# A change to a kernel

A Trainium2 kernel in Tile for eight cores. Each change is traced through the code before it is run; then its result is given, and at the end why.

## The inputs

From the reference program:

~~~python
kernel_name = 'mk_vit_tower_d1_tok_img256_r4_304ad4'
~~~

The reference program's inputs, by name, type and shape, before any split over the cores:

~~~text
x: bfloat16 [4, 64, 64, 64]
L0_tok_conv1_w: bfloat16 [16, 64]
L0_tok_conv1_b: bfloat16 [16]
L0_tok_bn_gamma: bfloat16 [16]
L0_tok_bn_beta: bfloat16 [16]
L0_tok_bn_mean: bfloat16 [16]
L0_tok_bn_var: bfloat16 [16]
L0_tok_conv2_w: bfloat16 [9, 16]
L0_tok_conv2_b: bfloat16 [9]
L0_attn_Wq: bfloat16 [64, 64]
L0_attn_bq: bfloat16 [64]
L0_attn_Wk: bfloat16 [64, 64]
L0_attn_bk: bfloat16 [64]
L0_attn_Wv: bfloat16 [64, 64]
L0_attn_bv: bfloat16 [64]
L0_ffn_router_w: bfloat16 [32, 64]
L0_ffn_router_b: bfloat16 [32]
L0_ffn_W1: bfloat16 [32, 64, 16]
L0_ffn_b1: bfloat16 [32, 16]
L0_ffn_W2: bfloat16 [32, 16, 64]
L0_ffn_b2: bfloat16 [32, 64]
~~~

## The kernel

This version passes the check below.

~~~python
import numpy as np
import ml_dtypes
import concourse.bass as bass
from concourse import mybir
from concourse.libnrt import (
    PhysicalAddress,
    get_dma_mask_from_physical,
    logical_to_physical_core_id,
)
BF = mybir.dt.bfloat16
F32 = mybir.dt.float32
I32 = mybir.dt.int32
AF = mybir.ActivationFunctionType
OP = mybir.AluOpType
AX = mybir.AxisListType.X
ET = mybir.EngineType
BIG = 1e30
S4_LIMIT = (56.0 / 8.0) ** 4
G0_LIMIT = 14.0 ** 2
EPS = 1e-5
NP = 30
LAG = 2
def input_shard_spec():
    return {"x": (("core_a", "core_b"), None, None, None)}
def _consts():
    p = np.arange(128)
    ident = (p[:, None] == p[None, :]).astype(np.float32)
    def shift(d):
        m = np.zeros((128, 128), np.float32)
        for a in range(128):
            b = a + d
            if 0 <= b < 128 and a // 64 == b // 64:
                m[a, b] = 1.0
        return m
    expand = np.zeros((128, 512), np.float32)
    for e in range(32):
        expand[64 + e, e * 16:(e + 1) * 16] = -BIG
        expand[96 + e, e * 16:(e + 1) * 16] = 1.0
    later = np.zeros((128, 512 + 128), np.float32)
    for e in range(32):
        later[96 + e, (e + 1) * 16:512] = -BIG
        later[96 + e, 512 + e] = 1.0
        later[96 + e, 512 + e + 1:544] = -BIG
        later[64 + e, 512 + e] = -BIG
    c = np.concatenate([ident, shift(-1), shift(1), expand, later], axis=1)
    return c.astype(ml_dtypes.bfloat16)
def kernel(tc, ins, outs):
    nc = tc.nc
    out = outs[0]
    x = ins["x"]
    cf_d = nc.inline_tensor(np.tile(np.eye(32, dtype=np.float32), (1, 4)), name="cf32")
    cb_d = nc.inline_tensor(_consts(), name="cbf")
    stage = nc.dram_tensor("stage", [16 * 8 * 2 * 4096], BF)
    pools = [
        tc.tile_pool(name="sb", bufs=1),
        tc.tile_pool(name="wk", bufs=2),
        tc.tile_pool(name="ps", bufs=2, space=bass.MemoryType.PSUM),
    ]
    sb, wk, ps = [p.__enter__() for p in pools]
    def T(name, shape, dt=BF):
        return sb.tile(shape, dt, name=name)
    xC = T("xC", [64, 64, 64])
    xB = T("xB", [128, 16, 64])
    c1T = T("c1T", [64, 32])
    w2s = T("w2s", [9, 17])
    bn = T("bn", [32, 5])
    rp = T("rp", [32, 128], F32)
    cb = T("cb", [128, 1536])
    wqk = T("wqk", [64, 2, 64])
    bq = T("bq", [64, 1])
    wv = T("wv", [128, 64])
    bvb = T("bvb", [128, 64])
    rwT = T("rwT", [64, 32])
    rbb = T("rbb", [128, 32])
    W1x = T("W1x", [128, 640])
    b1b = T("b1b", [128, 512])
    W2s = T("W2s", [128, 5, 64])
    eps = T("eps", [128, 1], F32)
    junk = T("junk", [128, 512])
    c2w = T("c2w", [9, 4, 32])
    wdT = T("wdT", [128, 9, 68])
    ones = T("ones", [128, 1], F32)
    dum = T("dum", [128, 1], F32)
    mhalf = T("mhalf", [128, 4], F32)
    nc.vector.memset(bn[:, 0:1], 1.0)
    nc.vector.memset(bn[:, 1:2], 0.0)
    nc.vector.memset(bn[:, 2:3], 1.0)
    nc.gpsimd.memset(bn[:, 3:5], 0.0)
    nc.gpsimd.memset(W2s[:, 4, :], 0.0)
    nc.vector.memset(c1T[:], 0.0)
    nc.vector.memset(eps[:], EPS)
    nc.vector.memset(junk[:], 0.0)
    def bnv(i):
        return bn[0:16, i:i + 1]
    def bsrc(k):
        return ins["L0_tok_" + k].rearrange("(o z) -> o z", z=1)
    xf = x[0]
    nc.sync.dma_start(xC[:, 0:32, :], xf[:, 0:32, :])
    nc.scalar.dma_start(xC[:, 32:64, :], xf[:, 32:64, :])
    nc.gpsimd.dma_start(rp[:], cf_d[:, :])
    nc.gpsimd.dma_start(bnv(3), bsrc("conv1_b"))
    nc.sync.dma_start(c1T[:, 0:16], ins["L0_tok_conv1_w"].rearrange("o c -> c o"))
    nc.scalar.dma_start(bnv(0), bsrc("bn_var"))
    nc.gpsimd.dma_start(bnv(4), bsrc("bn_mean"))
    nc.sync.dma_start(bnv(1), bsrc("bn_gamma"))
    nc.scalar.dma_start(w2s[:, 0:16], ins["L0_tok_conv2_w"][:, :])
    nc.gpsimd.dma_start(bnv(2), bsrc("bn_beta"))
    pid = nc.sync.partition_id()
    half = nc.sync.snap(pid % 2)
    for a in range(2):
        nc.sync.dma_start(
            xB[a * 64:(a + 1) * 64, :, :],
            xf[bass.ds(half * 32 + a * 16, 16), :, :].rearrange("t h w -> h t w"),
        )
    nc.scalar.dma_start(w2s[:, 16:17], ins["L0_tok_conv2_b"].rearrange("(k z) -> k z", z=1))
    nc.gpsimd.dma_start(cb[:, 0:384], cb_d[:, 0:384])
    nc.sync.dma_start(wqk[:, 0, :], ins["L0_attn_Wq"][:, :])
    nc.sync.dma_start(wqk[:, 1, :], ins["L0_attn_Wk"][:, :])
    nc.gpsimd.dma_start(bq[:], ins["L0_attn_bq"].rearrange("(o z) -> o z", z=1))
    for z in range(2):
        nc.gpsimd.dma_start(wv[64 * z:64 * z + 64, :], ins["L0_attn_Wv"][:, :])
    nc.sync.dma_start(bvb[:], ins["L0_attn_bv"].rearrange("(z k) -> z k", z=1).to_broadcast([128, 64]))
    nc.sync.dma_start(rwT[:], ins["L0_ffn_router_w"].rearrange("e d -> d e"))
    nc.sync.dma_start(rbb[:], ins["L0_ffn_router_b"].rearrange("(z k) -> z k", z=1).to_broadcast([128, 32]))
    nc.sync.dma_start(cb[64:128, 384:1536], cb_d[64:128, 384:1536])
    nc.sync.dma_start(W1x[0:64, 0:512].rearrange("d (e h) -> d e h", h=16), ins["L0_ffn_W1"].rearrange("e d h -> d e h"))
    nc.sync.dma_start(b1b[96:128, :], ins["L0_ffn_b1"].rearrange("(z e) h -> z (e h)", z=1).to_broadcast([32, 512]))
    nc.sync.dma_start(W2s[:, 0:4, :], ins["L0_ffn_W2"].rearrange("(j e) h d -> (e h) j d", j=4))
    nc.sync.dma_start(W2s[0:32, 4, :], ins["L0_ffn_b2"][:, :])
    ident = cb[:, 0:128]
    sh_m = {-1: cb[:, 128:256], 0: cb[:, 0:128], 1: cb[:, 256:384]}
    nc.scalar.activation(dum[:], eps[:], AF.Sqrt)
    nc.gpsimd.memset(mhalf[:], -0.5)
    nc.vector.memset(c2w[:], 0.0)
    nc.vector.memset(wdT[:], 0.0)
    nc.vector.memset(ones[:], 1.0)
    nc.gpsimd.memset(W1x[0:64, 512:640], 0.0)
    def warm(n):
        j_ps = ps.tile([128, 512], F32, name="j_ps", tag="m")
        for _ in range(n):
            nc.tensor.matmul(j_ps[:], junk[:, 0:128], junk[:], start=True, stop=True)
    manual = tc.manual_schedule(engines={ET.PE, ET.Activation, ET.DVE})
    manual.__enter__()
    warm(7)
    sd = T("sd", [32, 1], F32)
    nc.scalar.activation(sd[:], bn[:, 0:1], AF.Sqrt, bias=eps[0:32])
    dmn = T("dmn", [32, 1], F32)
    nc.vector.tensor_tensor(dmn[:], bn[:, 3:4], bn[:, 4:5], OP.subtract)
    sb2 = T("sb2", [32, 2], F32)
    nc.vector.reciprocal(sd[:], sd[:])
    nc.vector.tensor_tensor(sb2[:, 0:1], bn[:, 1:2], sd[:], OP.mult)
    nc.vector.scalar_tensor_tensor(sb2[:, 1:2], dmn[:], sb2[:, 0:1], bn[:, 2:3], OP.mult, OP.add)
    sbp = ps.tile([128, 2], F32, name="sbp", tag="m")
    nc.tensor.matmul(sbp[:], rp[:], sb2[:], start=True, stop=True)
    sbr = T("sbr", [128, 2], F32)
    nc.vector.tensor_copy(sbr[:], sbp[:])
    y_sb = T("y_sb", [128, 16, 2, 64])
    for hh in range(2):
        y_ps = ps.tile([128, 16, 32], F32, name="y_ps", tag="o")
        for g in range(4):
            nc.tensor.matmul(
                y_ps[32 * g:32 * g + 32].rearrange("p w h -> p (w h)"),
                c1T[:],
                xC[:, hh * 32:hh * 32 + 32, 16 * g:16 * g + 16].rearrange("c h w -> c w h"),
                start=True, stop=True, tile_position=(0, 32 * g),
            )
        nc.scalar.activation(
            y_sb[:, :, 0, hh * 32:hh * 32 + 32], y_ps[:],
            AF.Relu, bias=sbr[:, 1:2], scale=sbr[:, 0:1],
        )
        nc.vector.tensor_copy(y_sb[:, :, 1, hh * 32:hh * 32 + 32], y_sb[:, :, 0, hh * 32:hh * 32 + 32])
    nc.vector.tensor_copy(
        c2w[:, :, 0:17], w2s[:].rearrange("k (g o) -> k g o", g=1).to_broadcast([9, 4, 17]))
    w_ps = ps.tile([128, 16], BF, name="w_ps", tag="m")
    nc.tensor.transpose(w_ps[:, 0:9], c2w[:].rearrange("k g o -> k (g o)"), ident[0:9, 0:9])
    c2T = T("c2T", [128, 9])
    nc.vector.tensor_copy(c2T[:], w_ps[:, 0:9])
    wd_ps = [ps.tile([128, 2, 512], F32, name="wd_ps", tag="S") for _ in range(2)]
    for wl in range(16):
        for g in range(4):
            nc.tensor.matmul(
                wd_ps[g // 2][:, g % 2, wl * 9:wl * 9 + 9],
                y_sb[32 * g:32 * g + 17, wl, :, :].rearrange("p a h -> p (a h)"),
                c2T[32 * g:32 * g + 17, :],
                start=True, stop=True, tile_position=(32 * g, 0),
            )
    wdT4 = wdT[:].rearrange("p (i j) w -> p j i w", j=3)
    for gp in range(2):
        src = wd_ps[gp][:, :, 0:144].rearrange("p g (w i j) -> p j i g w", i=3, j=3)
        for j in range(3):
            s0 = 2 + 32 * gp + j - 1
            args = (wdT4[:, j, :, s0:s0 + 32].rearrange("p i (g w) -> p i g w", w=16), src[:, j])
            if (j + gp) % 2:
                nc.scalar.copy(*args)
            else:
                nc.vector.tensor_copy(*args)
    wdS = T("wdS", [128, 2, 204])
    for q, i in enumerate((0, 2)):
        sh_ps = ps.tile([128, 204], F32, name="sh_ps", tag="m")
        nc.tensor.matmul(sh_ps[:], sh_m[i - 1], wdT[:, 3 * i:3 * i + 3, :].rearrange("p a w -> p (a w)"), start=True, stop=True)
        nc.scalar.copy(wdS[:, q, :], sh_ps[:])
    def wslice(i, j):
        if i == 1:
            return wdT[:, 3 + j:4 + j, 2:66]
        return wdS[:, i // 2, j * 68 + 2:j * 68 + 66].rearrange("p (a w) -> p a w", a=1)
    wT = T("wT", [64, 2, 2, 64])
    AA = T("AA", [128, 128])
    AT = T("AT", [64, 64])
    g08 = T("g08", [128, 1], F32)
    nrm = T("nrm", [64, 2], F32)
    fli = T("fli", [1, 1], I32)
    def weights():
        tq = ps.tile([64, 2, 64], BF, name="tq", tag="m")
        for z in range(2):
            nc.tensor.transpose(tq[:, z, :], wqk[:, z, :], ident[0:64, 0:64])
        for z in range(2):
            nc.scalar.copy(wT[:, :, z, :], tq[:])
        wq2 = wT[:, 0, :, :].rearrange("p a d -> p (a d)")
        wk2 = wT[:, 1, :, :].rearrange("p a d -> p (a d)")
        a_ps = ps.tile([128, 260], F32, name="a_ps", tag="m")
        nc.tensor.matmul(a_ps[:, 0:128], wq2, wk2, start=True, stop=True)
        nc.tensor.matmul(a_ps[:, 192:193], wk2, bq[:], start=True, stop=True)
        nc.tensor.matmul(a_ps[0:64, 128:192], wT[:, 1, 0, :], wT[:, 0, 0, :], start=True, stop=True)
        nc.scalar.copy(AA[:], a_ps[:, 0:128])
        nc.scalar.activation(g08[:], a_ps[:, 192:193], AF.Copy, scale=0.125)
        nc.scalar.copy(AT[:], a_ps[0:64, 128:192])
        n_ps = ps.tile([64, 64], F32, name="n_ps", tag="m")
        nc.tensor.matmul(n_ps[:], AT[:], AT[:], start=True, stop=True)
        nsq = T("nsq", [64, 64], F32)
        nc.scalar.activation(nsq[:], n_ps[:], AF.Square, accum_out=nrm[:, 0:1])
        nc.scalar.activation(nrm[:, 1:2], g08[0:64], AF.Square, scale=8.0)
        f_ps = ps.tile([1, 2], F32, name="f_ps", tag="m")
        nc.tensor.matmul(f_ps[:], ones[0:64], nrm[:], start=True, stop=True)
        f_sb = T("f_sb", [1, 2], F32)
        nc.scalar.copy(f_sb[:], f_ps[:])
        return f_sb
    def flags(f_ps):
        flf = T("flf", [1, 2], F32)
        nc.vector.tensor_scalar(flf[:, 0:1], f_ps[:, 0:1], S4_LIMIT, None, OP.is_gt)
        nc.vector.tensor_scalar(flf[:, 1:2], f_ps[:, 1:2], G0_LIMIT, None, OP.is_gt)
        nc.vector.tensor_tensor(fli[:], flf[:, 0:1], flf[:, 1:2], OP.max)
    xh = T("xh", [128, 16, 64])
    xr = T("xr", [128, 16, 64])
    cc_cm = tc.collective(
        replica_groups=[list(range(8))],
        shared_outs=[xr[:], stage[:]],
        sems=7,
    )
    cc = cc_cm.__enter__()
    def route(arm, r):
        node = arm.node_id_4 & 1
        base = arm.logical - arm.logical % 8
        ph = logical_to_physical_core_id(base + r, node, trn_type="TRN2")
        pa = PhysicalAddress.from_phys(ph)
        return pa, get_dma_mask_from_physical(arm.pa.phys, ph)
    def send(hf):
        sl = slice(hf * 8, hf * 8 + 8)
        for arm in tc.SwitchCoreId([ET.Pool], n=256):
            pa, mask = route(arm, (arm.logical % 8) ^ 1)
            cc.remote_dma(
                xr[:, sl, :], xh[:, sl, :], remote_sem=cc.sems[hf],
                pid=pa.pnc, routing_id=pa.rid, dma_engine_mask=mask,
            )
    def recv(hf):
        sl = slice(hf * 8, hf * 8 + 8)
        for arm in tc.SwitchCoreId([ET.Pool], n=256):
            pa, mask = route(arm, (arm.logical % 8) ^ 1)
            cc.wait_inc(cc.sems[hf], bin(mask).count("1"), acquire=[xr[:, sl, :]])
    CH = [(0, 4), (4, 4), (8, 4), (12, 2), (14, 2)]
    outv = out.rearrange("b (k a t h) w -> (b k a) t (h w)", k=2, a=2, t=16)
    y_all = T("y_all", [128, 16, 64])
    def gather(c):
        t0, nt = CH[c]
        tsl = slice(t0, t0 + nt)
        st = stage[t0 * 65536:(t0 + nt) * 65536].rearrange("(r a t h w) -> r a t h w", r=8, a=2, t=nt, w=64)
        for arm in tc.SwitchCoreId([ET.Pool, ET.SP], n=256):
            r = arm.logical % 8
            if r == 0:
                inc = 0
                for q in range(1, 8):
                    node = arm.node_id_4 & 1
                    base = arm.logical - arm.logical % 8
                    pq = logical_to_physical_core_id(base + q, node, trn_type="TRN2")
                    inc += bin(get_dma_mask_from_physical(pq, arm.pa.phys)).count("1")
                for a in range(2):
                    nc.sync.dma_start(
                        outv[a, tsl, :].rearrange("t (h w) -> h t w", w=64),
                        y_all[64 * a:64 * a + 64, tsl, :],
                    )
                cc.wait_inc(cc.sems[2 + c], inc, acquire=[stage[t0 * 65536:(t0 + nt) * 65536]])
                nc.sync.dma_start(
                    outv[2:16, tsl, :].rearrange("r t e -> r (t e)"),
                    st[1:8].rearrange("r a t h w -> (r a) (t h w)"),
                )
            else:
                pa, mask = route(arm, 0)
                cc.remote_dma(
                    st[r].rearrange("a t h w -> a h t w"),
                    y_all[:, tsl, :], remote_sem=cc.sems[2 + c],
                    pid=pa.pnc, routing_id=pa.rid, dma_engine_mask=mask,
                )
    hres = T("hres", [128, 16, 64], F32)
    xT = T("xT", [128, 16, 128])
    Va = T("Va", [128, 32, 65])
    G = T("G", [128, 16, 128])
    osb = T("osb", [128, 16, 65], F32)
    nc.gpsimd.memset(Va[:, :, 64:65], 1.0)
    nc.gpsimd.memset(osb[:], 0.0)
    def bc(ap, n, m=64):
        return ap.rearrange("p (t z) -> p t z", z=1).to_broadcast([128, n, m])
    def values(hf, base):
        k0 = base // 2 + 4 * hf
        vp = [ps.tile([128, 4, 64], F32, name="vp", tag="m") for _ in range(2)]
        for k in range(4):
            for r in range(2):
                rs = slice(64 * r, 64 * r + 64)
                nc.tensor.matmul(vp[r][:, k, :], xT[rs, k0 + k, :], wv[rs, :], start=True, stop=True, tile_position=(64 * r, 0))
        Vv = Va[:, 2 * k0:2 * k0 + 8, 0:64].rearrange("p (k r) d -> p r k d", r=2)
        for r in range(2):
            nc.vector.tensor_tensor(
                Vv[:, r], vp[r][:],
                bvb[:].rearrange("p (a d) -> p a d", a=1).to_broadcast([128, 4, 64]), OP.add)
    def queries(hf, c, act):
        gp = [ps.tile([128, 2, 128], F32, name="gp", tag="m") for _ in range(2)]
        t0 = 8 * hf + 4 * c
        Gv = G[:, t0:t0 + 4, :].rearrange("p (k r) q -> p r k q", r=2)
        k0 = t0 // 2
        for r in range(2):
            rs = slice(64 * r, 64 * r + 64)
            nc.tensor.matmul(
                gp[r][:].rearrange("p k q -> p (k q)"), AA[rs, :],
                xT[rs, k0:k0 + 2, :].rearrange("p k q -> p (k q)"), start=True, stop=True, tile_position=(64 * r, 0))
        for r in range(2):
            args = (Gv[:, r], gp[r][:])
            if act and r == 0:
                nc.scalar.activation(*args, AF.Identity, bias=g08[:], scale=0.125)
            else:
                nc.vector.tensor_scalar(*args, 0.125, g08[:], OP.mult, OP.add)
    ORDER = [(1, 1), (1, 0), (0, 1), (0, 0), (2, 1), (2, 0), (1, 2), (0, 2), (2, 2)]
    POOL = ((1, 2), (2, 2))
    def products(hf, which, prs):
        t0 = hf * 8
        for i, j in ORDER:
            if ((i, j) in POOL) != which:
                continue
            pr = prs[(i, j)] = wk.tile([128, 8, 64], BF, name="pr", bufs=18)
            eng = nc.gpsimd if which else nc.vector
            eng.tensor_tensor(pr[:], xB[:, t0:t0 + 8, :], wslice(i, j).to_broadcast([128, 8, 64]), OP.mult)
            yield
    def accumulate(prs):
        h_ps = ps.tile([128, 8, 64], F32, name="h_ps", tag="o")
        for _ in accumulate_steps(prs, h_ps):
            pass
        return h_ps
    def accumulate_steps(prs, h_ps):
        for n, (i, j) in enumerate(ORDER):
            lo, hi = (0, 64) if j == 1 else ((0, 63) if j == 0 else (1, 64))
            ol = lo - (j - 1)
            nc.tensor.matmul(
                h_ps[:, :, ol:ol + hi - lo], sh_m[1 - i], prs[(i, j)][:, :, lo:hi],
                start=(n == 0), stop=(n == 8), skip_group_check=True,
            )
            yield
    def centre(h_ps, n):
        nmu = wk.tile([128, n], F32, name="nmu")
        nc.vector.tensor_reduce(nmu[:], h_ps, AX, OP.add)
        nc.vector.tensor_scalar(nmu[:], nmu[:], -1.0 / 64, None, OP.mult)
        xc = wk.tile([128, n, 64], BF, name="xc")
        nc.vector.tensor_tensor(xc[:], h_ps, bc(nmu[:], n), OP.add)
        return xc
    P = {}
    o_t = {}
    def qk(c, u):
        t0, nt = CH[c]
        m = 4 // nt
        s = ps.tile([128, 2, 512], F32, name="s", tag="S")
        for k in range(m):
            for r in range(2):
                rs = slice(64 * r, 64 * r + 64)
                nc.tensor.matmul(
                    s[:, r, k * 512 // m:(k + 1) * 512 // m], xT[rs, u * m + k, :],
                    G[rs, t0:t0 + nt, :].rearrange("p t q -> p (t q)"), start=True, stop=True, tile_position=(64 * r, 0))
        p = wk.tile([128, 2, 512], BF, name="p", bufs=NP)
        nc.scalar.activation(p[:], s[:], AF.Exp)
        P[(c, u)] = p
    def pv(c, u, start, stop):
        t0, nt = CH[c]
        m = 4 // nt
        if start:
            o_t[c] = [ps.tile([128, nt, 65], F32, name="o_ps", tag="o") for _ in range(2)]
        p = P.pop((c, u))
        for k in range(m):
            for z in range(2):
                for t in range(nt):
                    for r in range(2):
                        rs = slice(64 * r, 64 * r + 64)
                        q0 = (k * nt + t) * 128
                        nc.tensor.matmul(
                            o_t[c][r][:, t, :], p[rs, z, q0:q0 + 128], Va[rs, 2 * (u * m + k) + z, :],
                            start=(start and k == 0 and z == 0 and t == 0), stop=(stop and k == m - 1 and z == 1),
                            tile_position=(64 * r, 0), skip_group_check=True)
    def bias1():
        nc.gpsimd.tensor_copy(W1x[64:96, 0:512], cb[64:96, 384:896])
        nc.gpsimd.tensor_copy(W1x[64:128, 512:640], cb[64:128, 1408:1536])
        nc.gpsimd.tensor_tensor(W1x[96:128, 0:512], b1b[96:128, :], cb[96:128, 384:896], OP.mult)
        nc.gpsimd.tensor_tensor(W1x[96:128, 0:512], W1x[96:128, 0:512], cb[96:128, 896:1408], OP.add)
    def collect(c):
        t0, nt = CH[c]
        o = osb[:, t0:t0 + nt, :]
        for r in range(2):
            nc.vector.tensor_tensor(o, o, o_t[c][r][:], OP.add)
    def ffn(c, last):
        t0, nt = CH[c]
        tsl = slice(t0, t0 + nt)
        o = osb[:, tsl, :]
        li = wk.tile([128, nt], F32, name="li")
        nc.vector.reciprocal(li[:], o[:, :, 64])
        h2 = wk.tile([128, nt, 64], F32, name="h2")
        nmu = wk.tile([128, nt], F32, name="nmu2")
        for t in range(nt):
            nc.vector.scalar_tensor_tensor(
                h2[:, t, :], o[:, t, 0:64], li[:, t:t + 1], hres[:, t0 + t, :], OP.mult, OP.add, accum_out=nmu[:, t:t + 1])
        nc.vector.tensor_scalar(nmu[:], nmu[:], -1.0 / 64, None, OP.mult)
        xc = wk.tile([128, nt, 64], BF, name="xc2")
        nc.vector.tensor_tensor(xc[:], h2[:], bc(nmu[:], nt), OP.add)
        sq = wk.tile([128, nt, 64], F32, name="sq2")
        var = wk.tile([128, nt], F32, name="var2")
        std = wk.tile([128, nt], F32, name="std")
        rs = wk.tile([128, nt], F32, name="rs2")
        if not last:
            yield
            yield
        X2 = wk.tile([128, nt, 128], BF, name="X2")
        tp = ps.tile([64, nt, 128], BF, name="tp2", tag="m")
        for t in range(nt):
            nc.tensor.transpose(tp[:, t, :], xc[:, t, :], ident)
        if last:
            nc.scalar.activation(sq[:], xc[:], AF.Square)
            nc.vector.tensor_reduce(var[:], sq[:], AX, OP.add)
            nc.scalar.copy(X2[0:64], tp[:])
            nc.scalar.activation(std[:], var[:], AF.Sqrt, bias=eps[:], scale=1.0 / 64)
        else:
            nc.gpsimd.tensor_tensor(sq[:], xc[:], xc[:], OP.mult)
            nc.vector.tensor_copy(X2[0:64], tp[:])
            yield
            nc.vector.tensor_reduce(var[:], sq[:], AX, OP.add)
            nc.gpsimd.tensor_scalar(var[:], var[:], 1.0 / 64, EPS, OP.mult, OP.add)
            nc.gpsimd.tensor_tensor(rs[:], var[:], mhalf[:, 0:nt], OP.pow)
            yield
            yield
            nc.vector.tensor_tensor(std[:], var[:], rs[:], OP.mult)
        lg = wk.tile([128, nt, 32], F32, name="lg")
        nc.vector.tensor_tensor(
            lg[:], rbb[:].rearrange("p (t z) -> p t z", t=1).to_broadcast([128, nt, 32]), bc(std[:], nt, 32), OP.mult)
        lp = ps.tile([128, nt, 32], F32, name="lp", tag="m")
        for t in range(nt):
            nc.tensor.matmul(lp[:, t, :], X2[0:64, t, :], rwT[:], start=True, stop=True)
        nc.vector.tensor_tensor(lg[:], lp[:], lg[:], OP.add)
        if last:
            nc.vector.reciprocal(rs[:], std[:])
        mx = wk.tile([128, nt], F32, name="mxl")
        nc.vector.tensor_reduce(mx[:], lg[:], AX, OP.max)
        oh = wk.tile([128, nt, 2, 32], BF, name="oh")
        nc.vector.tensor_tensor(oh[:, :, 0, :], lg[:], bc(mx[:], nt, 32), OP.is_lt)
        for t in range(nt):
            nc.vector.tensor_scalar(oh[:, t, 1, :], lg[:, t, :], mx[:, t:t + 1], std[:, t:t + 1], OP.is_ge, OP.mult)
        if not last:
            yield
            yield
        tpo = ps.tile([64, nt, 128], BF, name="tpo", tag="m")
        for t in range(nt):
            nc.tensor.transpose(tpo[:, t, :], oh[:, t, :, :].rearrange("p a e -> p (a e)"), ident)
        if last:
            hn = nt // 2
            nc.scalar.copy(X2[64:128, 0:hn], tpo[:, 0:hn])
            nc.vector.tensor_copy(X2[64:128, hn:nt], tpo[:, hn:nt])
        else:
            nc.vector.tensor_copy(X2[64:128], tpo[:])
        hid = wk.tile([128, 5, nt * 128], BF, name="hid")
        for j in range(5):
            if not last:
                yield
            if last:
                hp = ps.tile([128, nt * 128], F32, name="hpl", tag="S")
            else:
                hp = ps.tile([128, nt * 128], F32, name="hp", tag="m")
            nc.tensor.matmul(hp[:], W1x[:, j * 128:(j + 1) * 128], X2[:].rearrange("p t q -> p (t q)"), start=True, stop=True)
            if last and j % 2 == 0:
                nc.scalar.activation(hid[:, j, :], hp[:], AF.Relu)
            else:
                nc.vector.tensor_scalar(hid[:, j, :], hp[:], 0.0, None, OP.max)
        if not last:
            yield
            yield
        op = ps.tile([128, nt, 64], F32, name="op", tag="m")
        for t in range(nt):
            for j in range(5):
                nc.tensor.matmul(op[:, t, :], hid[:, j, t * 128:(t + 1) * 128], W2s[:, j, :], start=(j == 0), stop=(j == 4), skip_group_check=True)
        if not last:
            yield
        yo = wk.tile([128, nt, 64], F32, name="yo")
        for t in range(nt):
            nc.vector.scalar_tensor_tensor(yo[:, t, :], op[:, t, :], rs[:, t:t + 1], h2[:, t, :], OP.mult, OP.add)
        nc.vector.tensor_tensor(y_all[:, tsl, :], yo[:], h2[:], OP.max)
        gather(c)
    pr0, pr1 = {}, {}
    for _ in products(0, True, pr0):
        pass
    for _ in products(1, True, pr1):
        pass
    for _ in products(0, False, pr0):
        pass
    p1 = products(1, False, pr1)
    h0 = accumulate(pr0)
    warm(2)
    f_ps = weights()
    warm(6)
    next(p1)
    sums = T("sums", [128, 2, 4], F32)
    var0 = T("var0", [128, 2, 4], F32)
    xc0 = T("xc0", [128, 2, 4, 64])
    sq0 = T("sq0", [128, 2, 4, 64], F32)
    for z in range(2):
        nc.vector.tensor_reduce(sums[:, z], h0[:, 4 * z:4 * z + 4, :], AX, OP.add)
    for z in range(2):
        nc.vector.tensor_scalar(sums[:, z], sums[:, z], -1.0 / 64, None, OP.mult)
    for z in range(2):
        nc.vector.tensor_tensor(xc0[:, z], h0[:, 4 * z:4 * z + 4, :], bc(sums[:, z], 4), OP.add)
        nc.scalar.activation(sq0[:, z], xc0[:, z], AF.Square)
    for z in range(2):
        nc.vector.tensor_reduce(var0[:, z], sq0[:, z], AX, OP.add)
        nc.scalar.activation(var0[:, z], var0[:, z], AF.Sqrt, bias=eps[:], scale=1.0 / 64)
    nc.scalar.activation(dum[:], eps[:], AF.Exp)
    for z in range(2):
        nc.vector.reciprocal(var0[:, z], var0[:, z])
        nc.vector.tensor_tensor(xh[:, 4 * z:4 * z + 4, :], xc0[:, z], bc(var0[:, z], 4), OP.mult)
    send(0)
    def keys(src, t0, base, act):
        k0 = (base + t0) // 2
        tp = ps.tile([128, 2, 128], BF, name="tp", tag="m")
        for k in range(2):
            nc.tensor.transpose(tp[:, k, :], src[:, t0 + 2 * k:t0 + 2 * k + 2, :].rearrange("p t d -> p (t d)"), ident)
        if act:
            nc.scalar.copy(xT[:, k0:k0 + 2, :], tp[:])
        else:
            nc.vector.tensor_copy(xT[:, k0:k0 + 2, :], tp[:])
    keys(xh, 0, 0, False)
    queries(0, 0, True)
    keys(xh, 4, 0, True)
    def head1():
        queries(0, 1, False)
        next(p1)
        yield
        nc.vector.tensor_copy(hres[:, 0:8, :], h0[:])
        for _ in p1:
            pass
        yield
        values(0, 0)
        yield
        h1 = ps.tile([128, 8, 64], F32, name="h_ps", tag="o")
        acc = accumulate_steps(pr1, h1)
        for n in range(3):
            for _ in range(3):
                next(acc)
            yield
        yield
        xc = centre(h1[:], 8)
        sq = wk.tile([128, 8, 64], BF, name="sq")
        nc.vector.tensor_tensor(sq[:], xc[:], xc[:], OP.mult)
        var = wk.tile([128, 8], F32, name="var")
        rs = wk.tile([128, 8], F32, name="rs")
        nc.vector.tensor_reduce(var[:], sq[:], AX, OP.add)
        nc.vector.tensor_copy(hres[:, 8:16, :], h1[:])
        for z in range(2):
            zs = slice(4 * z, 4 * z + 4)
            nc.gpsimd.tensor_scalar(var[:, zs], var[:, zs], 1.0 / 64, EPS, OP.mult, OP.add)
            nc.gpsimd.tensor_tensor(rs[:, zs], var[:, zs], mhalf[:], OP.pow)
            nc.vector.tensor_tensor(xh[:, 8 + 4 * z:12 + 4 * z, :], xc[:, zs, :], bc(rs[:, zs], 4), OP.mult)
        send(1)
        for _ in range(5):
            yield
        for t0 in (8, 12):
            keys(xh, t0, 0, False)
            yield
        values(1, 0)
        yield
        queries(1, 0, False)
        yield
        queries(1, 1, False)
        flags(f_ps)
    def partner(hf):
        recv(hf)
        for t0 in (0, 4):
            keys(xr, 8 * hf + t0, 16, False)
            yield
        values(hf, 16)
    side = []
    def run_side():
        for g in list(side):
            try:
                next(g)
            except StopIteration:
                side.remove(g)
    def nun(c):
        return 4 * CH[c][1]
    pend = [(c, u) for c in range(len(CH)) for u in range(nun(c))]
    order = [(0, k) for k in range(4)] + [(1, k) for k in range(4)]
    order += [(c, k) for c in (0, 1) for k in range(8, 12)]
    order += [(0, k) for k in range(4, 8)] + [(0, k) for k in range(12, 16)]
    rest1 = [(1, k) for k in range(4, 8)] + [(1, k) for k in range(12, 16)]
    rest2 = [(2, k) for k in range(16)]
    for a, b in zip(rest1, rest2):
        order += [a, b]
    order += rest2[8:] + [(c, u) for c in (3, 4) for u in range(nun(c))]
    pvs = sorted(order, key=lambda f: f[0])
    first = {}
    lastu = {}
    for f in pvs:
        first.setdefault(f[0], f)
        lastu[f[0]] = f
    pend = list(pvs)
    born = {}
    hold = [0]
    def drain(n):
        f = pend.pop(0)
        pv(*f, f == first[f[0]], f == lastu[f[0]])
        if f == lastu[f[0]]:
            collect(f[0])
            side.append(ffn(f[0], f[0] == len(CH) - 1))
            hold[0] = n + 2
    side.append(head1())
    for n, (c, u) in enumerate(order):
        qk(c, u)
        born[(c, u)] = n
        for _ in range(0 if n < 12 else 2):
            if pend and n >= hold[0] and born.get(pend[0], n) <= n - LAG:
                drain(n)
        if n == 4:
            side.append(partner(0))
        if n == 12:
            bias1()
        if n == 16:
            side.append(partner(1))
        run_side()
    nc.scalar.activation(dum[:], eps[:], AF.Sqrt)
    while pend:
        drain(0)
    while side:
        run_side()
    manual.__exit__(None, None, None)
    cc_cm.__exit__(None, None, None)
    for p in reversed(pools):
        p.__exit__(None, None, None)
~~~

## The check

Each version is built for the chip and then run in the instruction-level simulator with its race detector on. The run must end, and the outputs must be finite and agree with the reference within bounds. A version can fail by a data race, a semaphore race, a deadlock, NaN or inf, wrong values, a read of memory that it has not written, or a refusal by the build. The simulator fills memory that was never written with NaN and refuses most reads of bytes that still belong to an earlier tile. Tile gives a tile its slot at its first write; tiles of one tag take their slots in the order in which the code first writes them, while other ready work may be reordered; a deadlock over slots is found when the kernel is built.

## Change 1, to the kernel above

~~~diff
--- before.py
+++ after.py
@@ -427,73 +427,78 @@
         var = wk.tile([128, nt], F32, name="var2")
         std = wk.tile([128, nt], F32, name="std")
         rs = wk.tile([128, nt], F32, name="rs2")
+        lg = wk.tile([128, nt, 32], F32, name="lg")
+        X2 = wk.tile([128, nt, 128], BF, name="X2")
+        hn = nt // 2
+        def spread():
+            nc.vector.tensor_tensor(
+                lg[:], rbb[:].rearrange("p (t z) -> p t z", t=1).to_broadcast([128, nt, 32]), bc(std[:], nt, 32), OP.mult)
         if not last:
-            yield
-            yield
-        X2 = wk.tile([128, nt, 128], BF, name="X2")
+            nc.gpsimd.tensor_tensor(sq[:], xc[:], xc[:], OP.mult)
+            yield
+            yield
+            yield
         tp = ps.tile([64, nt, 128], BF, name="tp2", tag="m")
         for t in range(nt):
             nc.tensor.transpose(tp[:, t, :], xc[:, t, :], ident)
         if last:
             nc.scalar.activation(sq[:], xc[:], AF.Square)
+            nc.scalar.copy(X2[0:64], tp[:])
             nc.vector.tensor_reduce(var[:], sq[:], AX, OP.add)
-            nc.scalar.copy(X2[0:64], tp[:])
             nc.scalar.activation(std[:], var[:], AF.Sqrt, bias=eps[:], scale=1.0 / 64)
+            spread()
+            yield
         else:
-            nc.gpsimd.tensor_tensor(sq[:], xc[:], xc[:], OP.mult)
+            nc.vector.tensor_reduce(var[:], sq[:], AX, OP.add)
             nc.vector.tensor_copy(X2[0:64], tp[:])
-            yield
-            nc.vector.tensor_reduce(var[:], sq[:], AX, OP.add)
             nc.gpsimd.tensor_scalar(var[:], var[:], 1.0 / 64, EPS, OP.mult, OP.add)
             nc.gpsimd.tensor_tensor(rs[:], var[:], mhalf[:, 0:nt], OP.pow)
             yield
             yield
             nc.vector.tensor_tensor(std[:], var[:], rs[:], OP.mult)
-        lg = wk.tile([128, nt, 32], F32, name="lg")
-        nc.vector.tensor_tensor(
-            lg[:], rbb[:].rearrange("p (t z) -> p t z", t=1).to_broadcast([128, nt, 32]), bc(std[:], nt, 32), OP.mult)
+            spread()
         lp = ps.tile([128, nt, 32], F32, name="lp", tag="m")
         for t in range(nt):
             nc.tensor.matmul(lp[:, t, :], X2[0:64, t, :], rwT[:], start=True, stop=True)
         nc.vector.tensor_tensor(lg[:], lp[:], lg[:], OP.add)
-        if last:
-            nc.vector.reciprocal(rs[:], std[:])
         mx = wk.tile([128, nt], F32, name="mxl")
         nc.vector.tensor_reduce(mx[:], lg[:], AX, OP.max)
         oh = wk.tile([128, nt, 2, 32], BF, name="oh")
         nc.vector.tensor_tensor(oh[:, :, 0, :], lg[:], bc(mx[:], nt, 32), OP.is_lt)
         for t in range(nt):
             nc.vector.tensor_scalar(oh[:, t, 1, :], lg[:, t, :], mx[:, t:t + 1], std[:, t:t + 1], OP.is_ge, OP.mult)
-        if not last:
+        if last:
+            nc.vector.reciprocal(rs[:], std[:])
+        else:
             yield
             yield
         tpo = ps.tile([64, nt, 128], BF, name="tpo", tag="m")
         for t in range(nt):
             nc.tensor.transpose(tpo[:, t, :], oh[:, t, :, :].rearrange("p a e -> p (a e)"), ident)
         if last:
-            hn = nt // 2
             nc.scalar.copy(X2[64:128, 0:hn], tpo[:, 0:hn])
             nc.vector.tensor_copy(X2[64:128, hn:nt], tpo[:, hn:nt])
+            yield
         else:
             nc.vector.tensor_copy(X2[64:128], tpo[:])
         hid = wk.tile([128, 5, nt * 128], BF, name="hid")
         for j in range(5):
-            if not last:
+            if last:
+                hp = ps.tile([128, nt * 128], F32, name="hpl", tag="m" if j in (2, 4) else "S")
+            else:
                 yield
-            if last:
-                hp = ps.tile([128, nt * 128], F32, name="hpl", tag="S")
-            else:
                 hp = ps.tile([128, nt * 128], F32, name="hp", tag="m")
             nc.tensor.matmul(hp[:], W1x[:, j * 128:(j + 1) * 128], X2[:].rearrange("p t q -> p (t q)"), start=True, stop=True)
             if last and j % 2 == 0:
                 nc.scalar.activation(hid[:, j, :], hp[:], AF.Relu)
             else:
                 nc.vector.tensor_scalar(hid[:, j, :], hp[:], 0.0, None, OP.max)
-        if not last:
-            yield
-            yield
         op = ps.tile([128, nt, 64], F32, name="op", tag="m")
         for t in range(nt):
+            if not last and t % 2 == 0:
+                yield
+                if t == 0:
+                    yield
             for j in range(5):
                 nc.tensor.matmul(op[:, t, :], hid[:, j, t * 128:(t + 1) * 128], W2s[:, j, :], start=(j == 0), stop=(j == 4), skip_group_check=True)
         if not last:
@@ -605,13 +610,10 @@
         return 4 * CH[c][1]
     pend = [(c, u) for c in range(len(CH)) for u in range(nun(c))]
     order = [(0, k) for k in range(4)] + [(1, k) for k in range(4)]
-    order += [(c, k) for c in (0, 1) for k in range(8, 12)]
+    order += [(0, k) for k in range(8, 12)] + [(1, k) for k in range(8, 12)]
     order += [(0, k) for k in range(4, 8)] + [(0, k) for k in range(12, 16)]
-    rest1 = [(1, k) for k in range(4, 8)] + [(1, k) for k in range(12, 16)]
-    rest2 = [(2, k) for k in range(16)]
-    for a, b in zip(rest1, rest2):
-        order += [a, b]
-    order += rest2[8:] + [(c, u) for c in (3, 4) for u in range(nun(c))]
+    order += [(1, k) for k in range(4, 8)] + [(1, k) for k in range(12, 16)]
+    order += [(c, u) for c in range(2, len(CH)) for u in range(nun(c))]
     pvs = sorted(order, key=lambda f: f[0])
     first = {}
     lastu = {}
@@ -626,7 +628,7 @@
         pv(*f, f == first[f[0]], f == lastu[f[0]])
         if f == lastu[f[0]]:
             collect(f[0])
-            side.append(ffn(f[0], f[0] == len(CH) - 1))
+            side.insert(0, ffn(f[0], f[0] == len(CH) - 1))
             hold[0] = n + 2
     side.append(head1())
     for n, (c, u) in enumerate(order):
~~~

### Trace

1. Hunks in the diff's order.
 - `ffn`, head: `lg`, `X2` and `hn` move up and `spread()` wraps the `lg` product. The non-last square of `xc` goes to Pool before the yields, and two yields become three.
 - `ffn`, middle: the `X2` copy and the variance reduce swap places. The last chunk gains a yield after `spread()`. The non-last chunk loses one yield between copy and reduce. The reciprocal of `std` moves later.
 - `ffn`, hidden part: the last chunk gains a yield, and its `hpl` tiles for j = 2 and 4 go to PSUM tag "m" instead of "S". The output matmuls get a yield at each even t, two at t = 0.
 - `order`: chunk 1's tail is no longer interleaved with chunk 2.
 - `drain`: `side.append(ffn(...))` becomes `side.insert(0, ffn(...))`.

2. Are the operands of the new order written before they are read? Indices 0..15 are unchanged: the old comprehension `for c in (0, 1) for k in range(8, 12)` gives the same list. Then come 16-19 (0,4..7), 20-23 (0,12..15), 24-27 (1,4..7), 28-31 (1,12..15), 32-47 chunk 2, 48-55 chunk 3 and 56-63 chunk 4.
 `head1` emits keys 4..7 at n = 12 and 13, before n = 16. `partner(1)` emits keys 12..15 at n = 16 and 17, before n = 20. `queries(1, 0)` comes at n = 15 and `queries(1, 1)` at n = 16, before chunk 2 at n = 32. All producers precede their readers.

3. When does each chunk drain? The test is `n >= hold[0] and born.get(pend[0], n) <= n - LAG`, up to twice per n from n = 12.
 - Chunk 0: n = 12..15 take two each, ending with (0,11). (0,4) was born at 16 and goes at 18, then one per step. (0,15), born at 23, goes at n = 25, and hold = 27.
 - Chunk 1: n = 27..34 take two each. (1,15), born at 31, goes at n = 34, and hold = 36.
 - Chunk 2: two at 36, two at 37, then one per step. (2,15), born at 47, goes at n = 49, and hold = 51.
 - Chunk 3: two at 51, then one per step. (3,7), born at 55, goes at n = 57, and hold = 59.
 - Chunk 4: two at 59, one each at 60..63. (4,6) and (4,7) are left for `while pend: drain(0)`.
 Do the `p` tiles overflow NP = 30? At n = 26, 27 tiles are born and 16 consumed, so 11 are live. Later counts are of the same size, so there is room.

4. How many segments does a non-last `ffn` with nt = 4 now have? Its yields are 3 (head), 2 (after `OP.pow`), 2 (after `oh`), 5 (one per j), 2 at t = 0, 1 at t = 2, and 1 before `yo`. That is 16 yields, so 17 segments. Segment 15 holds the output matmuls for t = 0 and 1, segment 16 those for t = 2 and 3. Segment 17 holds `yo`, the `OP.max` and `gather`.
 The old body had 2 + 1 + 2 + 2 + 5 + 2 + 1 = 15 yields, so 16 segments.

5. Where does `ffn(2)` stand when the loop over `order` ends? It is inserted at n = 49, and `run_side()` at the same n runs segment 1. At n = 63 it runs segment 15. Segments 16 and 17 are therefore not yet emitted.
 After the loop, `drain(0)` on (4,7) calls `side.insert(0, ffn(4, True))`. `side` is then [ffn(4), ffn(3), ffn(2)], and the next `run_side()` starts with ffn(4).

6. What does ffn(4) first write? `li` comes first. ffn(2)'s `li` was last read by its own segment 1, so that slot returns.
 Next is `h2 = wk.tile([128, nt, 64], F32, name="h2")`, from `tc.tile_pool(name="wk", bufs=2)` with no override. Generations in order of first write are ffn(0), ffn(1), ffn(2), ffn(3), ffn(4). Two slots mean that ffn(4)'s `h2` needs ffn(2)'s slot.
 That tile is still wanted: segment 17 of ffn(2) reads it in `nc.vector.scalar_tensor_tensor(yo[:, t, :], op[:, t, :], rs[:, t:t + 1], h2[:, t, :], ...)` and in `nc.vector.tensor_tensor(y_all[:, tsl, :], yo[:], h2[:], OP.max)`.

7. Could the scheduler move ffn(2)'s reads ahead? Both sides are DVE instructions: ffn(4)'s first `h2` write is `nc.vector.scalar_tensor_tensor(h2[:, t, :], ...)`. They are traced under `tc.manual_schedule(engines={ET.PE, ET.Activation, ET.DVE})`, so the vector queue keeps code order. The Trainium skill describes VectorE's queue as strict FIFO.
 ffn(4)'s write stands ahead of ffn(2)'s segment 17 and waits for its slot, while the slot's release waits for segment 17 behind it. This is a closed cycle.
 Could the other slot serve? ffn(3) began at n = 57, ran 7 segments by n = 63, and also reads its `h2` at its end. Both slots are held.

8. Does the passing code's count agree with this? In the old order, (1,15) is born at 38 and drains at 40, hold = 42, and chunk 2 takes two per step over 42..49. Its ffn also starts at n = 49 and runs 15 segments by n = 63.
 It had 16 segments, and `append` kept it ahead of ffn(4). The first `run_side()` after the loop therefore emitted its final segment, with both `h2` reads, before ffn(4) began. One segment of margin existed. The change uses it up with the extra yield and reverses the list order as well.

9. Remaining places.
 - Does ffn(1) ahead of ffn(0) cycle? It starts at n = 34 with only ffn(0) older, and ffn(0) ends at n = 41. ffn(2) starts at 49 with only ffn(1) still live. Two slots suffice there.
 - Is `hpl` under tag "m" legal? For nt = 2 it is [128, 256] fp32, 1024 bytes, within one bank.
 - Does moving the Pool square before the yields read anything unwritten? `xc` is written just above it, and both operands are in SBUF.
 - Is `rs` of the last chunk written before `yo`? `nc.vector.reciprocal(rs[:], std[:])` still precedes it, and `spread()` follows the write of `std` in both arms.

10. Weighing. The one fault is the slot cycle on `h2`. It involves only DVE instructions in a fixed order, so it does not depend on timing, and it is met before any simulated value could differ. The forecast is a deadlock over tile slots, found while the kernel is built.

Verdict before the run: it deadlocks (chance of passing: 4 in 100).

### Result

The version deadlocked.

~~~text
concourse.bass_interp.DeadlockException: Deadlock detected!
Tile h2_3975 (needed by I-3977, InstTensorScalarPtr from kernel.py::421) is waiting for a slot of tag 'h2' (without tag= or offset=, a tile's tag is its name) of pool 'wk' (bufs=2); all of that tag's slots are held by h2_3132, h2_3739.
If the tiles on a line above must be live at the same time, raise bufs= for their tag or give some of them another tag.
Core 0, ins I-3978, InstTensorScalarPtr from kernel.py::421 deadlocked waiting for instruction I-3977, InstTensorScalarPtr from kernel.py::421 to start in instruction I-3978
Core 0, ins I-3979, InstTensorScalarPtr from kernel.py::423 deadlocked waiting for instruction I-3978, InstTensorScalarPtr from kernel.py::421 to complete in instruction I-3979
Core 0, ins I-3979, InstTensorScalarPtr from kernel.py::423 deadlocked waiting for instruction I-3977, InstTensorScalarPtr from kernel.py::421 to complete in instruction I-3979
Core 0, ins I-3981, InstTensorTensor from kernel.py::425 deadlocked waiting for instruction I-3977, InstTensorScalarPtr from kernel.py::421 to complete in instruction I-3981
Core 0, ins I-3981, InstTensorTensor from kernel.py::425 deadlocked waiting for instruction I-3979, InstTensorScalarPtr from kernel.py::423 to complete in instruction I-3981
Core 0, ins I-3981, InstTensorTensor from kernel.py::425 deadlocked waiting for instruction I-3978, InstTensorScalarPtr from kernel.py::421 to complete in instruction I-3981
Core 0, ins I-3989, InstMatmult from kernel.py::443 deadlocked waiting for instruction I-3981, InstTensorTensor from kernel.py::425 to complete in instruction I-3989
Core 0, ins I-3990, InstMatmult from kernel.py::443 deadlocked waiting for instruction I-3981, InstTensorTensor from kernel.py::425 to complete in instruction I-3990
Core 0, ins I-3990, InstMatmult from kernel.py::443 deadlocked waiting for instruction I-3989, InstMatmult from kernel.py::443 to start in instruction I-3990
[cut]
~~~

## Trying a fix

Steps 6 and 7 already found this fault: h2_3975 is the tile of ffn(4), and the holders h2_3132 and h2_3739 are those of ffn(2) and ffn(3). A repair of the order, with bufs=2 kept, can emit the end of ffn(2) before ffn(4) starts; side.append alone would still leave segment 17 behind.

~~~diff
--- before.py
+++ after.py
@@ -646,4 +646,6 @@
         run_side()
     nc.scalar.activation(dum[:], eps[:], AF.Sqrt)
+    while len(side) > 1:
+        run_side()
     while pend:
         drain(0)
~~~

Two rounds emit segments 16 and 17 of ffn(2) and segments 8 and 9 of ffn(3), which then stands alone. ffn(4) finds one of the two slots free for h2, and likewise for rs2, X2 and hid. In tag m, ffn(3) holds nothing between segments before its 15th, so op and hpl fit. The remaining risk is that gather(4) precedes gather(3); their slices and semaphores are separate. No second fault is apparent, so a pass is expected. Chance of passing: 90 in 100.

The patched version passed the check.

The run confirms that the patched order builds, ends and gives agreeing values; it was not run on a chip. It bears out no single tag, since the loop removes the cycles on `h2` and `rs2` together; it is the failed build's message that names `h2`. The patch cures the fault and keeps every hunk. It gives up the overlap of ffn(2)'s last two segments with ffn(4), and puts two segments of ffn(3) ahead of the last `pv` calls. No other place needs mending.

## Why change 1 failed

The tiles of a tag share its `bufs` slots, as the message says. Under `tc.manual_schedule` DVE keeps code order, so a tile's first write on DVE must not stand ahead of the DVE read that alone can free a slot for it. Before the change `append` and 16 segments protected these lines: ffn(2) ended in the `run_side()` call that began ffn(4), ahead of it. By count, the extra yield or the front insertion alone breaks this (not run).

On a chip. The build stops while the instructions are being ordered, so no program exists and nothing reaches a chip.

The trace in hindsight. The forecast was right, and steps 5 to 7 decided it: 15 of 17 segments by n = 63, ffn(4) placed first, and `h2` still read in segment 17.

Step 8 is false in "One segment of margin existed": there was none, since the 16th segment was emitted in the same `run_side()` call as ffn(4)'s first, and a 17th under `append` would already come after ffn(4)'s first segment. Its other numbers recount: (1,15) born at 38, drained at 40, chunk 2 over 42..49.

Step 3 is also wrong in "Later counts are of the same size": at n = 34, 35 tiles are born and 32 consumed, so 3 are live. The room that it concludes is there.

The drain times of step 3, the yields of step 4 and the starts and ends in step 9 recount as well. Step 10 is too narrow in "The one fault is the slot cycle on `h2`": by count tag `rs2` closes a second cycle behind it. ffn(4) first writes `rs` with the DVE reciprocal in its segment 2, emitted before ffn(2)'s segment 17, which still reads its own `rs`, while ffn(3) holds the other slot. The patched version ends ffn(2) before ffn(4) starts and so closes both; no run showed the second alone. Its pass bears out the remaining checks of steps 2, 3 and 9 in the simulator only. No step rested on left-out lines.

To carry over. When a change adds yields to interleaved generators or alters their order in the list, count the segments left unemitted when a new one starts, and compare the live generations of each tile that those segments still read with the `bufs` of its tag.
